# Graph feature propagation followed by an LSTM that selects its weight set

A Trainium2 kernel in raw Bass, and a series of changes to it. Each change is traced through the code, then its result is given.

The kernel works on ten 128-row node tiles of 512 features. It layer-normalises them, scatters edge weights through GpSimd into two DRAM adjacency arrays, scales the adjacency by exponentiated similarities, and runs ten propagation rounds through PSUM. A recurrent stage then goes row by row: the vector engine picks one of four weight sets, the tensor engine forms gate products in split fp16, and the scalar engine evaluates the activations. Input projections for the next 64 rows are computed during the current 64, one unit per step, through `wring`, `wcur`, PSUM bank 3 and the two halves of `gxb`. The five engines run separate instruction streams, ordered by semaphores that mostly count one increment per row, tile or step.

## The inputs

The reference program's inputs, by name, type and shape:

~~~text
x: float32 [1250, 512]
src: int32 [21250]
dst: int32 [21250]
edge_weight: float32 [21250]
L0_gnn_alpha: float32 [1]
L0_gnn_beta: float32 [1]
L0_gnn_sigma: float32 [1]
L0_ffn_W_ih: float32 [4, 2048, 512]
L0_ffn_W_hh: float32 [4, 2048, 512]
L0_ffn_b_ih: float32 [4, 2048]
L0_ffn_b_hh: float32 [4, 2048]
L0_ffn_W_sel: float32 [4, 1536]
L0_ffn_b_sel: float32 [4]
~~~

## The kernel

This version passes the check below. Parts that the changes do not touch are left out, as marked.

~~~python
import concourse.bass as bass
from concourse import mybir
from contextlib import ExitStack
def gnn_then_selected_lstm(
    nc: bass.Bass,
    x: bass.AP,
    src_main: bass.AP,
    src_tail: bass.AP,
    dst_main: bass.AP,
    dst_tail: bass.AP,
    ew_main: bass.AP,
    ew_tail: bass.AP,
    scalars: bass.AP,
    w_ih: bass.AP,
    w_hh: bass.AP,
    b_ih: bass.AP,
    b_hh: bass.AP,
    w_sel_state: bass.AP,
    w_sel_x: bass.AP,
    out: bass.AP,
):
    f32, f16, i32, u32 = mybir.dt.float32, mybir.dt.float16, mybir.dt.int32, mybir.dt.uint32
    ALU, ACT, AX = mybir.AluOpType, mybir.ActivationFunctionType, mybir.AxisListType
    P = 128
    N, D = x.shape
    RT = -(-N // P)
    NP = RT * P
    LAST = N - (RT - 1) * P
    KC = D // P
    S = w_sel_x.shape[2]
    G = 4
    SUB = D // P
    EC = src_main.shape[1]
    ET = src_tail.shape[0]
    NQ = 4
    ECP = -(-(EC + 1) // NQ) * NQ
    NN = NP * NP
    CW = NN // P + 1
    ITERS = 10
    COLS = [(c, min(512, NP - c)) for c in range(0, NP, 512)]
    TB = 64
    BLOCKS = -(-N // TB)
    UNITS = S * 4 * 4
    SG = S * G
    AHEAD = (BLOCKS - 1) * TB
    EPS = 1e-5
    A, B = 11, 13
    MS, OS = 15, 11
    GATE_SCALE = float(2 ** (A + B + 1))
    PIECES = ((0, 2 * P, 0), (2 * P, P, 3 * P), (3 * P, P, 2 * P))
    WB = 4
    WIT = S * KC * 2 // WB
    adj = [nc.dram_tensor(f"adjacency_{b}", (P * CW,), f32, kind="Internal").ap() for b in range(2)]
    pick_dram = nc.dram_tensor("guessed_sets", (NP,), i32, kind="Internal").ap()
    x1_dram = nc.dram_tensor("x1_rows", (NP, D), f32, kind="Internal").ap()
    ctx = ExitStack()
    with ctx:
        def sb(name, shape, dt, where=ctx):
            return where.enter_context(nc.sbuf_tensor(name, shape, dt))
        def sem(name):
            return ctx.enter_context(nc.semaphore(name))
        ident = sb("ident", [P, P], f32)
        ones = sb("ones", [P, P], f32)
# ... lines 64 to 83 left out
        with ExitStack() as graph:
            X = sb("X", [P, RT, D], f32, graph)
# ... lines 86 to 115 left out
        XB = adj_words[:, 0:RT * D].rearrange("p (t d) -> p t d", t=RT)
        T = adj_words[:, RT * D:2 * RT * D].rearrange("p (t d) -> p t d", t=RT)
        inv_b = sim[:, 0, :]
        WH = sb("WH", [P, S * KC, 2, 4, D], f16)
# ... lines 120 to 142 left out
        hist = xT
        pick_row = sb("pick_row", [1, NP], i32)
        x1_t = wring[:, 0:2, :, :].rearrange("p b k n -> p b (k n)")
        out_t = wring[:, 2:4, :, :].rearrange("p b k n -> p b (k n)")
        ps = ctx.enter_context(nc.psum_tensor("ps", [P, 8, 512], f32))
        gate_ps = ps[:, 0, 0:3 * P]
        ogate_ps = ps[:, 4, 0:P]
        logit_ps = ps[0:1, 1, 0:S]
        unit_ps = ps[:, 3, 0:TB]
        x_in = sem("x_in")
        square_ready = sem("square_ready")
        root_ready = sem("root_ready")
        edges_in = sem("edges_in")
        adj_zeroed = sem("adj_zeroed")
        places_free = [sem(f"places_free{b}") for b in range(NQ)]
        small_in = sem("small_in")
        zero_set = sem("zero_set")
        consts = sem("consts")
        masks = sem("masks")
# ... lines 162 to 170 left out
        kr_ready = [sem(f"kr_ready{b}") for b in range(NQ)]
        same_ready = [sem(f"same_ready{b}") for b in range(NQ)]
        earlier_ready = [sem(f"earlier_ready{b}") for b in range(NQ)]
        shift_ready = [sem(f"shift_ready{b}") for b in range(NQ)]
        total_mm = [sem(f"total_mm{b}") for b in range(NQ)]
        edge_out = [sem(f"edge_out{b}") for b in range(NQ)]
        places_ready = [sem(f"places_ready{b}") for b in range(NQ)]
        prop_ready = sem("prop_ready")
        scattered = [sem(f"scattered{b}") for b in range(2)]
        adj_in = sem("adj_in")
        adj_sum = sem("adj_sum")
        sim_mm = sem("sim_mm")
        sim_masked = sem("sim_masked")
        sim_exp = sem("sim_exp")
        adj_ready = sem("adj_ready")
        deg_mm = sem("deg_mm")
        prop_mm = sem("prop_mm")
        m_ready = sem("m_ready")
        m_high = sem("m_high")
        m_low = sem("m_low")
        t_ready = sem("t_ready")
        t_high = sem("t_high")
        t_low = sem("t_low")
# ... lines 194 to 213 left out
        h_ready = sem("h_ready")
        owsel_ready = sem("owsel_ready")
        lx_set = sem("lx_set")
        logits_mm = sem("logits_mm")
        lmax_ready = sem("lmax_ready")
        lmark_ready = sem("lmark_ready")
        pick_ready = sem("pick_ready")
        scatter_seen = sem("scatter_seen")
        pieces_seen = sem("pieces_seen")
        block_seen = sem("block_seen")
        pick_seen = sem("pick_seen")
        guess_mm = sem("guess_mm")
        settled = sem("settled")
        ogate_mm = sem("ogate_mm")
        oturned = sem("oturned")
        osum_ready = sem("osum_ready")
        otan_ready = sem("otan_ready")
        turned = sem("turned")
        gx_set = sem("gx_set")
# ... lines 233 to 244 left out
        EIT = ECP // NQ
        NCH = len(COLS)
        TQ = [(q, min(4, RT - q)) for q in range(0, RT, 4)]
        NTQ = KC * len(TQ)
        block = ctx.enter_context(nc.Block())
        @block.sync
        def _(sp):
            sp.wait_ge(zero_set, 1)
            sp.dma_start(X[:, 0:RT - 1, :], x[0:(RT - 1) * P, :].rearrange("(t p) d -> p t d", p=P)).then_inc(x_in, 16)
            sp.dma_start(X[0:LAST, RT - 1, :], x[(RT - 1) * P:N, :]).then_inc(x_in, 16)
            sp.wait_ge(zero_set, 2)
            for b in range(2):
                sp.dma_start(adj[b].rearrange("(p n) -> p n", p=P), Adj1[:, :]).then_inc(adj_zeroed, 16)
            for b in range(2):
                sp.wait_ge(scattered[b], 16 * EIT * (NQ // 2))
            sp.dma_start(Adj[:, :, :], adj[0][0:NN].rearrange("(t p n) -> p t n", p=P, n=NP)).then_inc(adj_in, 16)
            sp.dma_start(Adj1[:, 0:RT * NP].rearrange("p (t n) -> p t n", t=RT),
                         adj[1][0:NN].rearrange("(t p n) -> p t n", p=P, n=NP)).then_inc(adj_in, 16)
            sp.wait_ge(x1_ready, 1)
            sp.dma_start(x1_dram.rearrange("(t p) d -> p t d", p=P), X[:, :, :]).then_inc(x1_out, 16)
            sp.wait_ge(lx_ready, 1)
            sp.dma_start(pick_dram.rearrange("(t p) -> p t", p=P), pick_t[:, :], allow_slow_non_contiguous=True).then_inc(lx_out, 16)
            sp.wait_ge(x1_out, 16)
            sp.wait_ge(graph_free, 1)
            w_units = w_ih.rearrange("p s g (k u n) -> p s g k u n", k=KC, u=SUB)
            order = [0, 1, 3, 2]
            def load_unit(q, g, u):
                sp.dma_start(wring[:, u, :, :], w_units[:, bass.ds(q % S, 1), order[g], :, u, :].rearrange("p a k n -> p (a k) n")
                             ).then_inc(wring_in[u], 16)
            with sp.Fori(0, S) as q:
                for g in range(G):
                    for u in range(SUB):
                        sp.wait_ge(wring_free, sp.snap(q * (G * SUB) + (g * SUB + u + 1)))
                        load_unit(q, g, u)
            sp.wait_ge(lx_out, 16)
            sp.dma_start(pick_row[0:1, :], pick_dram.rearrange("(a t) -> a t", a=1)).then_inc(rows_in, 16)
            sp.wait_ge(wring_free, UNITS + SUB)
            for g in range(G):
                for u in range(SUB):
                    if g > 0:
                        sp.wait_ge(wcur_set, (g - 1) * SUB + u + 1)
                    load_unit(sp.snap(0), g, u)
            with sp.Fori(1, (BLOCKS - 1) * S) as q:
                for g in range(G):
                    for u in range(SUB):
                        sp.wait_ge(wcur_set, sp.snap(q * (G * SUB) + ((g - 1) * SUB + u + 1)))
                        load_unit(q, g, u)
            sp.wait_ge(wcur_set, AHEAD)
            for u in range(SUB):
                sp.wait_ge(wring_in[u], 16 * BLOCKS * SG)
            for t in range(RT):
                b = t % 2
                if t >= 2:
                    sp.wait_ge(out_sum, SUB * (t - 1))
                sp.dma_start(x1_t[:, b, :], x1_dram[t * P:(t + 1) * P, :]).then_inc(x1_back[b], 16)
            for b in range(2):
                sp.wait_ge(out_done[b], 16 * (RT // 2))
        @block.gpsimd
        def _(pool):
# ... lines 304 to 309 left out
            pool.affine_select(out=ident[:, :], in_=ident[:, :], compare_op=ALU.not_equal, fill=1.0, base=0,
                               pattern=[[-1, P]], channel_multiplier=1).then_inc(masks, 1)
            pool.iota(dump_i[:, :], pattern=[[0, 1]], base=NN, channel_multiplier=1).then_inc(masks, 1)
            last_word = pool.alloc_register("last_word")
            pool.reg_mov(last_word, P * CW - 1)
# ... lines 315 to 317 left out
            def scatter(q, n):
                pool.wait_ge(places_ready[q], n)
                pool.wait_ge(edge_out[q], n)
                pool.sem_inc(scatter_seen, 1)
                pool.indirect_dma_start(
                    out=adj[q % 2].rearrange("(n a) -> n a", a=1),
                    out_offset=bass.IndirectOffsetOnAxis(ap=where_[:, q, :], axis=0),
                    in_=total[:, q, :], in_offset=None, compute_op=ALU.add,
                    bounds_check=last_word, oob_is_err=True).then_inc(scattered[q % 2], 16)
            def landed(q, n16):
                pool.wait_ge(scattered[q % 2], n16)
                pool.sem_inc(places_free[q], 1)
# ... lines 330 to 350 left out
            for r in range(RT):
                pool.wait_ge(m_high, r + 1)
                pool.tensor_tensor(M_parts[:, 1, r, :], Adj[:, r, :], M_parts[:, 0, r, :], ALU.subtract).then_inc(m_low, 1)
            def low_part(new, r, n):
                pool.wait_ge(t_high, n)
                pool.tensor_tensor(new[:, 1, r, :], T[:, r, :], new[:, 0, r, :], ALU.subtract).then_inc(t_low, 1)
# ... lines 357 to 378 left out
            def logits_of(t):
                pool.tensor_tensor(lx_now[:, :], lx_t[:, bass.ds(t // P, 1), :].rearrange("p t s -> p (t s)"),
                                   ident[:, bass.ds(t % P, 1)].broadcast_to([P, S]), ALU.mult).then_inc(lx_set, 1)
            logits_of(pool.snap(0))
            def keep_state(t, n):
                pool.wait_ge(h_full, n)
                pool.tensor_copy(hist[:, :, bass.ds(t, 1)].rearrange("p s t -> p (s t)"), hfull[:, :]).then_inc(hist_free, 1)
            def next_logits(t, n):
                pool.wait_ge(logits_mm, n)
                logits_of(pool.snap(t + 1))
            with pool.Fori(0, BLOCKS - 1) as b:
                pool.wait_ge(unit_out, pool.snap(b * TB + 1))
                pool.tensor_copy(xcur[:, :, :], xT[:, :, bass.ds(b * TB + TB, TB)])
                with pool.Fori(0, TB // SUB) as i:
                    for u in range(SUB):
                        t = pool.snap(b * TB + i * SUB + u)
                        n = pool.snap(t + 1)
                        pool.wait_ge(wring_in[u], pool.snap(b * (16 * SG) + i * 16 + (16 * SG + 16)))
                        pool.wait_ge(unit_out, n)
                        pool.sem_inc(pieces_seen, 1)
                        pool.tensor_copy(wcur[:, :, :], wring[:, u, :, :]).then_inc(wcur_set, 1)
                        next_logits(t, n)
                        keep_state(t, n)
            with pool.Fori(AHEAD, N) as t:
                n = pool.snap(t + 1)
                next_logits(t, n)
                keep_state(t, n)
        @block.scalar
        def _(act):
            chain = [0]
            def link(ins):
                chain[0] += 1
                ins.then_inc(a, 1)
                act.wait_ge(a, chain[0])
# ... lines 413 to 421 left out
            act.wait_ge(scal_mm, 2)
            act.activation(ab[:, 0:2], scal_b[:, 0:2], ACT.Exp).then_inc(ab_ready, 1)
            act.activation(ab[:, 2:3], scal_b[:, 2:3], ACT.Exp, scale=-2.0).then_inc(ab_ready, 1)
            def take_root(n):
                act.wait_ge(square_ready, n)
                act.activation(root[:, :], square[:, :], ACT.Sqrt).then_inc(root_ready, 1)
            take_root(1)
            take_root(2)
            def evacuate_transposes(first):
                for k in range(KC):
                    for q, (r0, m) in enumerate(TQ):
                        i = first + k * len(TQ) + q
                        act.wait_ge(trans_mm, i + 1)
                        act.activation(xT[:, k, r0 * P:(r0 + m) * P], ps[:, i % 8, 0:m * P], ACT.Copy).then_inc(trans_out, 1)
            evacuate_transposes(0)
            act.wait_ge(ab_ready, 3)
            for r in range(RT):
                for c, (c0, m) in enumerate(COLS):
                    act.wait_ge(sim_mm, NCH * r + c + 1)
                    if c0 <= r * P < c0 + m:
                        act.wait_ge(sim_masked, r + 1)
                    if r >= 2:
                        act.wait_ge(adj_ready, r - 1)
                    act.activation(sim[:, r % 2, c0:c0 + m], ps[:, 2 + 3 * (r % 2) + c, 0:m], ACT.Exp,
                                   scale=ab[:, 3:4]).then_inc(sim_exp, 1)
            for r in range(RT):
                act.wait_ge(m_ready, r + 1)
                act.activation(M_parts[:, 0, r, :], Adj[:, r, :], ACT.Copy).then_inc(m_high, 1)
            def high_part(new, r, n):
                act.wait_ge(t_ready, n)
                act.activation(new[:, 0, r, :], T[:, r, :], ACT.Copy).then_inc(t_high, 1)
            for r in range(RT):
                high_part(O_parts[1], r, r + 1)
# ... lines 455 to 463 left out
            def load_half(i, b):
                act.wait_ge(whh_low[b], act.snap(i + 1))
                act.dma_start(wst[:, b, :, :].rearrange("p j n -> p (j n)"),
                              w_v[:, bass.ds(i * (WB // 2) + b // 2, 1), b % 2, :].rearrange("p a n -> p (a n)")).then_inc(whh_in[b], 16)
            def split_halves(i, more):
                for b in range(WB):
# ... lines 470 to 489 left out
            def gates_of(t):
                n = act.snap(t + 1)
                act.wait_ge(pick_ready, n)
                act.sem_inc(pick_seen, 1)
                r = act.value_load(pick[0:1, 0:1], min_val=1, max_val=S)
                act.activation(gx_now[:, :], gxb[:, bass.ds(t % (2 * TB), 1), bass.ds(r * (G * SUB) - G * SUB, G * SUB)].rearrange("p t c -> p (t c)"),
                               ACT.Copy).then_inc(gx_set, 1)
                act.wait_ge(gates_ready, n)
                act.activation(acts[:, 0:3 * SUB], gates[:, :], ACT.Tanh, scale=1.0 / GATE_SCALE).then_inc(acts_ready, 1)
                act.wait_ge(osum_ready, n)
                act.activation(otan[:, :], osum[:, 1, :], ACT.Tanh, scale=1.0 / GATE_SCALE).then_inc(otan_ready, 1)
                act.wait_ge(c_ready, act.snap(n + 1))
                act.activation(tanc[:, :], acts[:, 3 * SUB:4 * SUB], ACT.Tanh, scale=0.5).then_inc(tanc_ready, 1)
                return n
            with act.Fori(0, BLOCKS - 1) as b:
                with act.Fori(0, TB) as i:
                    n = gates_of(act.snap(b * TB + i))
                    act.wait_ge(unit_mm, n)
                    act.activation(gxb[:, bass.ds(((b + 1) % 2) * TB, TB), bass.ds(i, 1)].rearrange("p t c -> p (t c)"), unit_ps, ACT.Identity,
                                   scale=gscale[:, bass.ds(i, 1)], bias=ubias[:, bass.ds(i, 1)]).then_inc(unit_out, 1)
                act.wait_ge(unit_out, act.snap(b * TB + (TB + 1)))
                act.sem_inc(block_seen, 1)
            with act.Fori(AHEAD, N) as t:
                gates_of(t)
            for t in range(RT):
                b = t % 2
                rows = P if t < RT - 1 else LAST
                act.wait_ge(out_sum, SUB * (t + 1))
                act.dma_start(out[t * P:t * P + rows, :], out_t[0:rows, b, :]).then_inc(out_done[b], 16)
        @block.vector
        def _(dve):
            chain = [0]
            def link(ins):
                chain[0] += 1
                ins.then_inc(v, 1)
                dve.wait_ge(v, chain[0])
            dve.memset(X[:, RT - 1, :], 0.0).then_inc(zero_set, 1)
            dve.memset(Adj1[:, :], 0.0).then_inc(zero_set, 1)
            dve.memset(ones[:, :], 1.0).then_inc(consts, 1)
            dve.memset(ident[:, :], 0.0).then_inc(consts, 1)
            dve.memset(src_i[:, :], 0)
            dve.memset(dst_i[:, :], 0)
            dve.memset(ew[:, :], 0.0).then_inc(edge_ready, 1)
            for s in range(S):
                link(dve.memset(ramp[:, s:s + 1], float(S - s)))
            dve.wait_ge(scal_mm, 1)
            dve.tensor_copy(scal_b[:, :], ps[:, 7, 0:3 + S]).then_inc(scal_mm, 1)
            dve.wait_ge(ab_ready, 2)
            dve.tensor_scalar(ab[:, 3:4], ab[:, 2:3], 0.25, None, ALU.mult).then_inc(ab_ready, 1)
            roots = [0]
            def inverse_root(to):
                roots[0] += 1
                dve.sem_inc(square_ready, 1)
                dve.wait_ge(root_ready, roots[0])
                link(dve.reciprocal(to[:, :], root[:, :]))
                link(dve.tensor_tensor(newton[:, :], to[:, :], to[:, :], ALU.mult))
                link(dve.tensor_tensor(newton[:, :], newton[:, :], square[:, :], ALU.mult))
                link(dve.tensor_scalar(newton[:, :], newton[:, :], -0.5, 1.5, ALU.mult, ALU.add))
                link(dve.tensor_tensor(to[:, :], to[:, :], newton[:, :], ALU.mult))
            def layernorm_stats():
                for r in range(RT):
                    dve.bn_stats(stats[:, r, :], X[:, r, :]).then_inc(v, 1)
                    chain[0] += 1
                dve.wait_ge(v, chain[0])
                for r in range(RT):
                    dve.bn_aggr(mv[:, r, :], stats[:, r, :]).then_inc(v, 1)
                    chain[0] += 1
                dve.wait_ge(v, chain[0])
                link(dve.tensor_scalar(square[:, :], mv[:, :, 1], EPS, None, ALU.add))
                inverse_root(rstd)
# ... lines 560 to 567 left out
            for r in range(RT):
                dve.tensor_scalar(O1[:, r, :], O0[:, r, :], sumsq[:, r:r + 1], None, ALU.mult).then_inc(xn_ready, 1)
            dve.wait_ge(masks, 4)
            link(dve.tensor_copy(dump_f[:, :], dump_i[:, :]))
# ... lines 572 to 580 left out
            link(dve.tensor_scalar(to_dump[:, :], key[:, :], dump_f[:, 0:1], -1.0, ALU.subtract, ALU.mult))
            with dve.Fori(0, EIT) as i:
                n = dve.snap(i + 1)
                kcol = [key[:, bass.ds(i * NQ + b, 1)] for b in range(NQ)]
                dcol = [to_dump[:, bass.ds(i * NQ + b, 1)] for b in range(NQ)]
                for b in range(NQ):
                    dve.tensor_scalar(kdiag[:, b, :], ident[:, :], kcol[b], None, ALU.mult).then_inc(kd_ready[b], 1)
                for b in range(NQ):
                    dve.wait_ge(kr_ready[b], n)
                    dve.tensor_scalar(same[:, b, :], ps[:, 2 * b, 0:P], kcol[b], None, ALU.is_equal).then_inc(same_ready[b], 1)
                    dve.scalar_tensor_tensor(out=junk[:, b, :], in0=ps[:, 2 * b, 0:P], scalar=kcol[b], in1=below[:, :],
                                             op0=ALU.is_equal, op1=ALU.mult, accum_out=earlier[:, b:b + 1]).then_inc(earlier_ready[b], 1)
                for b in range(NQ):
                    dve.wait_ge(earlier_ready[b], n)
                    dve.scalar_tensor_tensor(out=shift[:, b:b + 1], in0=earlier[:, b:b + 1], scalar=1.0, in1=dcol[b],
                                             op0=ALU.min, op1=ALU.mult).then_inc(shift_ready[b], 1)
                for b in range(NQ):
                    dve.wait_ge(shift_ready[b], n)
                    dve.wait_ge(places_free[b], n)
                    dve.tensor_tensor(where_[:, b, :], shift[:, b:b + 1], kcol[b], ALU.add).then_inc(places_ready[b], 1)
                    dve.wait_ge(total_mm[b], n)
                    dve.tensor_copy(total[:, b, :], ps[:, 2 * b + 1, 0:1]).then_inc(edge_out[b], 1)
            dve.wait_ge(adj_in, 32)
            for r in range(RT):
                dve.tensor_tensor(Adj[:, r, :], Adj[:, r, :], Adj1[:, r * NP:(r + 1) * NP], ALU.add).then_inc(adj_sum, 1)
            for r in range(RT):
                c = r // 4
                q = r * P - COLS[c][0]
                dve.wait_ge(sim_mm, NCH * r + c + 1)
                blk = ps[:, 2 + 3 * (r % 2) + c, q:q + P]
                dve.tensor_tensor(blk, blk, not_ident[:, :], ALU.mult).then_inc(sim_masked, 1)
                dve.wait_ge(adj_sum, r + 1)
                dve.wait_ge(sim_exp, NCH * (r + 1))
                dve.tensor_tensor(Adj[:, r, :], Adj[:, r, :], sim[:, r % 2, :], ALU.mult).then_inc(adj_ready, 1)
            dve.wait_ge(deg_mm, 1)
            for c, (c0, m) in enumerate(COLS):
                link(dve.tensor_scalar(inv_b[:, c0:c0 + m], ps[:, c, 0:m], ab[:, 0:1], ab[:, 1:2], ALU.mult, ALU.add))
            link(dve.tensor_scalar(inv_b, inv_b, ab[:, 0:1], None, ALU.add))
            link(dve.reciprocal(inv_b, inv_b))
            for r in range(RT):
                link(dve.scalar_tensor_tensor(out=junk[:, 0, :], in0=inv_b[:, r * P:(r + 1) * P], scalar=1.0, in1=ident[:, :],
                                              op0=ALU.mult, op1=ALU.mult, accum_out=den[:, r:r + 1]))
            link(dve.tensor_scalar(adn[:, :], den[:, :], ab[:, 0:1], float(2 ** MS), ALU.mult, ALU.mult))
            link(dve.tensor_scalar(bdn[:, :], den[:, :], ab[:, 1:2], float(2 ** OS), ALU.mult, ALU.mult))
            link(dve.tensor_scalar(inv_b, inv_b, ab[:, 0:1], float(2 ** MS), ALU.mult, ALU.mult))
            for r in range(RT):
                link(dve.tensor_tensor(Adj[:, r, :], Adj[:, r, :], inv_b, ALU.mult))
                blk = Adj[:, r, r * P:(r + 1) * P]
                dve.scalar_tensor_tensor(out=blk, in0=ident[:, :], scalar=adn[:, r:r + 1], in1=blk,
                                         op0=ALU.mult, op1=ALU.add).then_inc(m_ready, 1)
            dve.wait_ge(m_low, RT)
            for r in range(RT):
                dve.tensor_scalar(T[:, r, :], O0[:, r, :], float(2 ** OS), None, ALU.mult).then_inc(t_ready, 1)
            for r in range(RT):
                link(dve.tensor_scalar(XB[:, r, :], O0[:, r, :], bdn[:, r:r + 1], None, ALU.mult))
            dve.sem_inc(prop_ready, 1)
            with dve.Fori(0, ITERS // 2) as i:
                for half in range(2):
                    for r in range(RT):
                        dve.wait_ge(prop_mm, dve.snap(i * (2 * RT) + (half * RT + r + 1)))
                        dve.scalar_tensor_tensor(out=T[:, r, :], in0=ps[:, r % 8, :], scalar=float(2.0 ** -MS), in1=XB[:, r, :],
                                                 op0=ALU.mult, op1=ALU.add).then_inc(t_ready, 1)
            dve.wait_ge(t_ready, (ITERS + 1) * RT)
            for r in range(RT):
# ... lines 645 to 678 left out
            with dve.Fori(0, SG) as q:
                for u in range(SUB):
                    unit = dve.snap(q * SUB + u)
                    dve.wait_ge(proj_mm, dve.snap(q * SUB + (u + 1)))
                    dve.tensor_scalar(gxb[:, 0:TB, bass.ds(unit, 1)].rearrange("p t c -> p (t c)"), ps[:, 4 + u, 0:TB],
                                      gscale[:, bass.ds(unit, 1)], ubias[:, bass.ds(unit, 1)], ALU.mult, ALU.add).then_inc(proj_out, 1)
            for b in range(WB):
                dve.wait_ge(whh_low[b], WIT + 1)
# ... lines 687 to 701 left out
            def choose(n):
                dve.wait_ge(logits_mm, n)
                dve.tensor_reduce(lmax[:, :], logit_ps, AX.X, ALU.max).then_inc(lmax_ready, 1)
                dve.wait_ge(lmax_ready, n)
                dve.scalar_tensor_tensor(out=lmark[:, :], in0=logit_ps, scalar=lmax[:, 0:1], in1=ramp[0:1, :],
                                         op0=ALU.is_ge, op1=ALU.mult).then_inc(lmark_ready, 1)
                dve.wait_ge(lmark_ready, n)
                dve.tensor_reduce(pick[:, :], lmark[:, :], AX.X, ALU.max).then_inc(pick_ready, 1)
            def cell(m):
                dve.wait_ge(guess_mm, m)
                dve.wait_ge(settled, m)
                dve.tensor_reduce(hsum[:, :], gate_ps.rearrange("p (c q) -> p c q", q=32), AX.X, ALU.add,
                                  apply_transpose=True).then_inc(turned, 1)
                dve.wait_ge(turned, m)
                dve.wait_ge(gx_set, m)
                dve.tensor_tensor(gates[:, :], hsum[:, :], gx_now[:, 0:3 * SUB], ALU.add).then_inc(gates_ready, 1)
                dve.wait_ge(ogate_mm, m)
                dve.tensor_reduce(osum[:, 0, :], ogate_ps.rearrange("p (c q) -> p c q", q=32), AX.X, ALU.add,
                                  apply_transpose=True).then_inc(oturned, 1)
                dve.wait_ge(oturned, m)
                dve.tensor_tensor(osum[:, 1, :], osum[:, 0, :], gx_now[:, 3 * SUB:4 * SUB], ALU.add).then_inc(osum_ready, 1)
                dve.wait_ge(acts_ready, m)
                dve.scalar_tensor_tensor(out=cprod[:, :], in0=acts[:, 0:2 * SUB], scalar=1.0, in1=acts[:, 2 * SUB:4 * SUB],
                                         op0=ALU.add, op1=ALU.mult).then_inc(cprod_ready, 1)
                dve.wait_ge(cprod_ready, m)
                dve.scalar_tensor_tensor(out=acts[:, 3 * SUB:4 * SUB], in0=cprod[:, SUB:2 * SUB], scalar=0.5, in1=cprod[:, 0:SUB],
                                         op0=ALU.mult, op1=ALU.add).then_inc(c_ready, 1)
                dve.wait_ge(otan_ready, m)
                dve.tensor_scalar(osig[:, :], otan[:, :], 1.0, float(2 ** B), ALU.add, ALU.mult).then_inc(osig_ready, 1)
                dve.wait_ge(hist_free, m)
                dve.scalar_tensor_tensor(out=owsel[:, :, :], in0=otan[:, :].rearrange("p (c a) -> p c a", a=1).broadcast_to([P, SUB, S]),
                                         scalar=1.0, in1=wselT[:, SUB:2 * SUB, :], op0=ALU.add, op1=ALU.mult).then_inc(owsel_ready, 1)
                dve.wait_ge(tanc_ready, m)
                dve.wait_ge(osig_ready, m)
# ... lines 736 to 740 left out
            def step(t):
                m = dve.snap(t + 2)
                cell(m)
                choose(m)
# ... lines 745 to 747 left out
            for t in range(RT):
# ... lines 749 to 756 left out
                for s in range(SUB):
                    dve.scalar_tensor_tensor(out=out_v[:, s, :, :],
                                             in0=ps[0:rows, 2 + b, s * P:(s + 1) * P].rearrange("p (j q) -> p j q", j=4),
                                             scalar=float(2.0 ** -(B + 1)), in1=x1_v[:, s, :, :],
                                             op0=ALU.mult, op1=ALU.add).then_inc(out_sum, 1)
        @block.tensor
        def _(pe):
            pe.wait_ge(consts, 1)
            pe.wait_ge(small_in, 16 * 5)
            nc.tensor.matmul(ps[:, 7, 0:3 + S], ones[0:1, :], scal[0:1, :], start=True, stop=True).then_inc(scal_mm, 1)
            pe.wait_ge(masks, 4)
            pe.wait_ge(scal_mm, 2)
            def transposes(src, first, ready, want):
                for k in range(KC):
                    for q, (r0, m) in enumerate(TQ):
                        i = first + k * len(TQ) + q
                        if i >= 8:
                            pe.wait_ge(trans_out, i - 7)
                        for r in range(r0, r0 + m):
                            if k == 0:
                                pe.wait_ge(ready, r + 1)
                            last = nc.tensor.transpose(ps[:, i % 8, (r - r0) * P:(r - r0 + 1) * P],
                                                       src[:, r, k * P:(k + 1) * P], ident[:, :])
                        last.then_inc(trans_mm, 1)
            transposes(O1, 0, xn_ready, 0)
            pe.wait_ge(trans_out, NTQ)
            with pe.Fori(0, EIT) as i:
                n = pe.snap(i + 1)
                for b in range(NQ):
                    pe.wait_ge(kd_ready[b], n)
                    nc.tensor.matmul(ps[:, 2 * b, 0:P], ones[:, :], kdiag[:, b, :], start=True, stop=True).then_inc(kr_ready[b], 1)
                for b in range(NQ):
                    pe.wait_ge(same_ready[b], n)
                    nc.tensor.matmul(ps[:, 2 * b + 1, 0:1], same[:, b, :], ew[:, bass.ds(i * NQ + b, 1)],
                                     start=True, stop=True).then_inc(total_mm[b], 1)
            for q in range(NQ):
                pe.wait_ge(edge_out[q], EIT)
            for r in range(RT):
                for c, (c0, m) in enumerate(COLS):
                    if r >= 2:
                        pe.wait_ge(sim_exp, NCH * (r - 2) + c + 1)
                    for k in range(KC):
                        last = nc.tensor.matmul(ps[:, 2 + 3 * (r % 2) + c, 0:m], xT[:, k, r * P:(r + 1) * P],
                                                xT[:, k, c0:c0 + m], start=(k == 0), stop=(k == KC - 1))
                    last.then_inc(sim_mm, 1)
            pe.wait_ge(adj_ready, RT)
            for c, (c0, m) in enumerate(COLS):
                for r in range(RT):
                    last = nc.tensor.matmul(ps[:, c, 0:m], ones[:, :], Adj[:, r, c0:c0 + m], start=(r == 0), stop=(r == RT - 1))
            last.then_inc(deg_mm, 1)
            pe.wait_ge(prop_ready, 1)
            with pe.Fori(0, ITERS // 2) as i:
                for half in range(2):
                    old = O_parts[1 - half]
                    for r in range(RT):
                        pe.wait_ge(t_ready, pe.snap(i * (2 * RT) + (half * RT + r + RT - (1 if r < RT - 8 else 7))))
                        for c in range(RT):
                            if r == 0:
                                pe.wait_ge(t_low, pe.snap(i * (2 * RT) + (half * RT + c + 1)))
                            for m_part, o_part in ((0, 0), (0, 1), (1, 0)):
                                last = nc.tensor.matmul(ps[:, r % 8, :], M_parts[:, m_part, c, r * P:(r + 1) * P], old[:, o_part, c, :],
                                                        start=(c == 0 and m_part + o_part == 0), stop=(c == RT - 1 and m_part == 1))
                        last.then_inc(prop_mm, 1)
            transposes(O1, NTQ, y_ready, 0)
            pe.wait_ge(trans_out, 2 * NTQ)
            pe.sem_inc(graph_free, 1)
            for t in range(RT):
                for k in range(KC):
                    last = nc.tensor.matmul(ps[:, 0, t * S:(t + 1) * S], xT[:, k, t * P:(t + 1) * P], wselx[:, k, :],
                                            start=(k == 0), stop=(k == KC - 1))
            last.then_inc(lx_mm, 1)
            pe.wait_ge(lx_ready, 1)
            with pe.Fori(0, SG) as q:
                for u in range(SUB):
# ... lines 831 to 833 left out
                    for k in range(KC):
                        last = nc.tensor.matmul(ps[:, 4 + u, 0:TB], wring[:, u, k, :], xT[:, k, 0:TB], start=(k == 0), stop=(k == KC - 1))
                    last.then_inc(proj_mm, 1)
                    pe.wait_ge(proj_mm, pe.snap(q * SUB + (u + 1)))
                    pe.sem_inc(wring_free, 1)
            for b in range(WB):
                pe.wait_ge(whh_low[b], WIT + 1)
            def logits(n):
                pe.wait_ge(lx_set, n)
                nc.tensor.matmul(logit_ps, ones[:, 0:1], lx_now[:, :], start=True, stop=False)
                pe.wait_ge(c_ready, n)
                for k in range(SUB):
                    nc.tensor.matmul(logit_ps, acts[:, 3 * SUB + k:3 * SUB + k + 1], wselT[:, k, :], start=False, stop=False)
                pe.wait_ge(tanc_ready, n)
                pe.wait_ge(owsel_ready, n)
                for k in range(SUB):
                    last = nc.tensor.matmul(logit_ps, tanc[:, k:k + 1], owsel[:, k, :], start=False, stop=(k == SUB - 1))
                last.then_inc(logits_mm, 1)
            def cell_products(s, done):
                for k in range(KC):
                    for part in range(2):
                        for j in range(4):
                            last = nc.tensor.matmul(gate_ps[32 * j:32 * j + 2, :], hparts[:, k, :], WH[:, s * KC + k, part, j, 0:3 * P],
                                                    start=(k == 0 and part == 0), stop=(k == KC - 1 and part == 1),
                                                    tile_position=(0, 32 * j))
                last.then_inc(done, 1)
            def output_products(s):
                for k in range(KC):
                    for part in range(2):
                        for j in range(4):
                            last = nc.tensor.matmul(ogate_ps[32 * j:32 * j + 2, :], hparts[:, k, :], WH[:, s * KC + k, part, j, 3 * P:4 * P],
                                                    start=(k == 0 and part == 0), stop=(k == KC - 1 and part == 1),
                                                    tile_position=(0, 32 * j))
                last.then_inc(ogate_mm, 1)
            def of_set(value, work):
                with pe.If_lt(value, 3):
                    with pe.If_lt(value, 2):
                        work(3)
                    with pe.Else():
                        work(2)
                with pe.Else():
                    with pe.If_lt(value, 4):
                        work(1)
                    with pe.Else():
                        work(0)
# ... lines 879 to 886 left out
                def guessed(s):
                    logits(n)
                    pe.wait_ge(h_ready, n)
                    cell_products(s, guess_mm)
                    pe.reg_load(guess_next, pick_row[0:1, bass.ds(t + 1, 1)])
                    pe.wait_ge(pick_ready, n)
                    pe.sem_inc(pick_seen, 1)
                    pe.reg_load(chosen, pick[0:1, 0:1])
                    with pe.If_eq(chosen, S - s):
                        pe.sem_inc(settled, 1)
                        output_products(s)
                def repeated(s):
                    cell_products(s, settled)
                    output_products(s)
# ... lines 901 to 903 left out
            with pe.Fori(0, AHEAD) as t:
                n = pe.snap(t + 1)
                step(t, n)
                pe.wait_ge(wcur_set, n)
                for k in range(KC):
                    last = nc.tensor.matmul(unit_ps, wcur[:, k, :], xcur[:, k, :], start=(k == 0), stop=(k == KC - 1))
# ... lines 910 to 920 left out
def kernel(**inputs):
# ... lines 922 to 926 left out
    P, D, S = 128, get["x"].shape[1], get["L0_ffn_W_ih"].shape[0]
# ... lines 928 to 930 left out
    def cut(a):
        return a[:main].reshape(P, main // P), a[main:].reshape(edges - main, 1)
    def by_unit(a):
        a = a.reshape(S, 4, 4, 4, 32)[::-1, order]
        return a.transpose(2, 4, 0, 1, 3).reshape(P, S * 16)
# ... lines 936 to 958 left out
    for name, a in arrays.items():
        a = np.ascontiguousarray(a)
        given[f"in_{name}"] = a
        args.append(nc.dram_tensor(f"in_{name}", a.shape, mb.dt.from_np(a.dtype), kind="ExternalInput").ap())
    out = nc.dram_tensor("out_rows", get["x"].shape, mb.dt.from_np(get["x"].dtype), kind="ExternalOutput").ap()
# ... lines 964 to 967 left out
~~~

## The check

Each version is built for the chip and then run in the instruction-level simulator with its race detector on. The run must end, and the outputs must be finite and agree with the reference within bounds. A version can fail by a data race (a PSUM bank conflict among them), a semaphore race, a deadlock, NaN or inf, wrong values, a read of memory that it has not written, or a refusal by the build. The simulator fills memory that was never written with NaN and refuses most reads of bytes that still belong to an earlier tile.

## Change 1, to the kernel above

~~~diff
--- before.py
+++ after.py
@@ -220,7 +220,6 @@
         pick_ready = sem("pick_ready")
         scatter_seen = sem("scatter_seen")
         pieces_seen = sem("pieces_seen")
-        block_seen = sem("block_seen")
         pick_seen = sem("pick_seen")
         guess_mm = sem("guess_mm")
         settled = sem("settled")
@@ -507,8 +506,6 @@
                     act.wait_ge(unit_mm, n)
                     act.activation(gxb[:, bass.ds(((b + 1) % 2) * TB, TB), bass.ds(i, 1)].rearrange("p t c -> p (t c)"), unit_ps, ACT.Identity,
                                    scale=gscale[:, bass.ds(i, 1)], bias=ubias[:, bass.ds(i, 1)]).then_inc(unit_out, 1)
-                act.wait_ge(unit_out, act.snap(b * TB + (TB + 1)))
-                act.sem_inc(block_seen, 1)
             with act.Fori(AHEAD, N) as t:
                 gates_of(t)
             for t in range(RT):
~~~

The change deletes the semaphore `block_seen` and, at the end of each scalar-engine block of `TB` steps, the wait on `unit_out` and the increment that followed it. Two things are to be checked: whether the last `gxb` write of a block has landed before `gates_of` reads that half in the next block, and whether each `gxb` half has been fully read before later activations overwrite it.

Let T = (b + 1) * `TB`. At step T − 1 the `ACT.Identity` activation writes column 63 of all 64 rows of half `((b + 1) % 2)` and raises `unit_out`. `gates_of(T)` then copies row T % 128 of `gxb`, the first row of that half, columns 16r − 16 to 16r − 1, so r = 4 takes column 63. In front stands `act.wait_ge(pick_ready, n)`, n = T + 1. That pick needs `logits_of(T)`, which GpSimd issues at step T − 1 behind `unit_out` ≥ T. At any step t below `AHEAD` the copy into `wcur` waits for `unit_out` ≥ t + 1, and activation t follows that copy through `wcur_set` and `unit_mm`, so threshold t + 1 excludes activation t. Threshold T reaches activation T − 2 only. Issue order is not completion order, so the last write and this read are unordered.

For the overwrite, every `gxb` copy is followed by `act.wait_ge(gates_ready, n)`, and the vector engine raises `gates_ready` only behind `dve.wait_ge(gx_set, m)`. All reads of a half land before the next block writes it. The data race is on the first place alone.

Verdict: it fails with a data race.

Result: the version failed with a data race.

~~~text
RaceCondition: Single-core race (core 0)
READ(gxb) without proper synchronization with prior op WRITE(gxb) which is Activation instruction #703, but this READ is only synchronized with Activation instructions through #702.
Prior Instruction I-1511 : ACT Activation out=[dt.float32@gxb_set:R[Activation_tmp_1509][[8192, 128], [64, 64]]] in=[dt.float32@ps_set+1536:[[4096, 128], [1, 64]], dt.float32@ubias_set:R[Activation_tmp_1493][[64, 128], [1, 1]], dt.float32@gscale_set:R[Activation_tmp_1495][[64, 128], [1, 1]], 0] func=ActivationFunctionType.Identity  update:S[unit_out]++1
Current Instruction I-1481 : ACT Activation out=[dt.float32@gx_now_set:[[16, 128], [1, 16]]] in=[dt.float32@gxb_set:R[Activation_tmp_1479][[8192, 128], [1, 16]], 0, 1, 0] func=ActivationFunctionType.Copy  update:S[gx_set]++1
~~~

## Change 2, to the kernel above

~~~diff
--- before.py
+++ after.py
@@ -395,8 +395,9 @@
                         n = pool.snap(t + 1)
                         pool.wait_ge(wring_in[u], pool.snap(b * (16 * SG) + i * 16 + (16 * SG + 16)))
                         pool.wait_ge(unit_out, n)
-                        pool.sem_inc(pieces_seen, 1)
                         pool.tensor_copy(wcur[:, :, :], wring[:, u, :, :]).then_inc(wcur_set, 1)
+                        pool.wait_ge(wcur_set, n)
+                        pool.sem_inc(wring_free, 1)
                         next_logits(t, n)
                         keep_state(t, n)
             with pool.Fori(AHEAD, N) as t:
~~~

The change drops the `pieces_seen` increment before the GpSimd copy into `wcur`, and after the copy adds a wait on `wcur_set` and an increment of `wring_free`. Two things are to be checked: whether the added `wring_free` increments leave every count that the sync engine waits for with its meaning, and whether the copy from `wring` is still held by the waits on `wring_in[u]` and `unit_out`.

The sync engine's first loop waits for `wring_free` at q * 16 + g * 4 + u + 1, thresholds 1 to 64, and then once at `UNITS + SUB`, 68. The four loads of `g` = 0 follow that wait directly, and the weight loads after them are paced by `wcur_set`. That first loop gives each `wring_in[u]` 16 loads, a count of 256. GpSimd's earliest copy waits for 16 * 16 + 16 = 272, the seventeenth load of the slot, which `load_unit(sp.snap(0), g, u)` issues behind the wait for 68. Every added increment therefore follows the sync engine's last wait on `wring_free`, and thresholds 1 to 68 keep their meaning.

The dropped `pool.sem_inc(pieces_seen, 1)` stood behind both waits and moved no data, and no printed line waits for `pieces_seen`. The `wring_in[u]` threshold rises by 16 per i and by 256 per block, one load per copy, and `pool.wait_ge(unit_out, n)` remains, so the copy issues behind both. The added wait asks for `wcur_set` ≥ t + 1. The copy just issued at step t is that increment, and its own waits have already passed, so it completes without needing anything after it.

Verdict: it passes the check.

Result: the version passed the check.

## Change 3, to the kernel above

~~~diff
--- before.py
+++ after.py
@@ -438,11 +438,7 @@
             for r in range(RT):
                 for c, (c0, m) in enumerate(COLS):
                     act.wait_ge(sim_mm, NCH * r + c + 1)
-                    if c0 <= r * P < c0 + m:
-                        act.wait_ge(sim_masked, r + 1)
-                    if r >= 2:
-                        act.wait_ge(adj_ready, r - 1)
-                    act.activation(sim[:, r % 2, c0:c0 + m], ps[:, 2 + 3 * (r % 2) + c, 0:m], ACT.Exp,
+                    act.activation(Adj[:, r, c0:c0 + m], ps[:, 5 + c, 0:m], ACT.Exp,
                                    scale=ab[:, 3:4]).then_inc(sim_exp, 1)
             for r in range(RT):
                 act.wait_ge(m_ready, r + 1)
~~~

The change makes the scalar engine's `Exp` read `ps[:, 5 + c, 0:m]` and write `Adj[:, r, c0:c0 + m]` in place of `sim`, without the waits on `sim_masked` and `adj_ready`. Two things are to be checked: whether bank `5 + c` holds row `r`'s masked products when it is read, and whether `Adj` and `sim` hold the operands that the vector engine's adjacency product expects.

The tensor engine puts row r in `ps[:, 2 + 3 * (r % 2) + c, 0:m]`: row 0 in banks 2, 3 and 4, row 1 in 5, 6 and 7. For r = 0, c = 0 `Exp` waits for `sim_mm` ≥ 1, raised by the four matmuls into bank 2, and then reads 512 columns of bank 5. Eight matmuls for row 0's other two chunks still precede row 1's first write there, and `Exp` waits for none of them. Earlier, transpose group i = 5 (k = 1, q = 2) filled bank 5 with the two tiles left of ten, 256 columns, and the edge loop wrote column 0 for b = 2. Columns 256 to 511 were never written, so the read meets uninitialised PSUM.

The adjacency product multiplies `Adj[:, r, :]` by `sim[:, r % 2, :]`. `Exp` now writes `Adj`, which the sync engine also loads with nothing ordering the two, and leaves `sim` without the exponentials. This second fault comes later: the product waits for `sim_exp`, which only follows these reads.

Verdict: it reads memory that it has not written, or goes out of bounds.

Result: the version read memory that it had not written, or went out of bounds.

~~~text
RuntimeError: Attempt to read data for psum tensor ps (id: 1) accessed memory that's partially uninitialized
~~~
